# A change to a kernel

A Trainium2 kernel in raw Bass. Each change is traced through the code before it is run; then its result is given, and at the end why.

## The inputs

From the reference program:

~~~python
kernel_name = 'mk_adaln_ffn_d1_seqx_r4_e41378'
_drawn_inputs = setup_inputs
def setup_inputs(seed: int=0):
    np.random.seed(seed)
    _w = jnp.asarray
    def _rec_inputs():
        import jax
        import jax.numpy as jnp
        _rk = jax.random.key(seed)
        x = -7.109e-05 + 0.9999 * jax.random.normal(jax.random.fold_in(_rk, 1), (128, 64, 1024), jnp.float32)
        _lenS = 64 - jax.random.randint(jax.random.fold_in(_rk, 7), (128,), 0, max(1, 64 // 4) + 1, jnp.int32)
        _lenS2 = 64 - jax.random.randint(jax.random.fold_in(_rk, 8), (128,), 0, max(1, 64 // 4) + 1, jnp.int32)
        itok_B_0_15 = jax.random.randint(jax.random.fold_in(_rk, 11), (128,), 0, 16, jnp.int32)
        return (x, itok_B_0_15)
    x, itok_B_0_15 = _rec_inputs()
    def _L0_cond_setup():
        import jax, jax.numpy as jnp
        import numpy as np
        NUM_CONDITIONS = 16
        IN_CH = 64
        OUT_CH = 64
        B = 64
        T = 1024
        key = jax.random.key(seed)
        k_x, k_w, k_c = jax.random.split(key, 3)
        x = jax.random.normal(k_x, (B, IN_CH, T), dtype=jnp.float32)
        bound = float(np.sqrt(6.0 / IN_CH))
        weights = jax.random.uniform(k_w, (NUM_CONDITIONS, IN_CH, OUT_CH), dtype=jnp.float32, minval=-bound, maxval=bound)
        condition = jax.random.randint(k_c, (B,), 0, NUM_CONDITIONS, dtype=jnp.int64)
        return {'x': x, 'weights': weights, 'condition': condition}
    _L0_cond_all = _L0_cond_setup()
    _L0_cond_in = {k: v for k, v in _L0_cond_all.items() if k in ('weights',)}
    del _L0_cond_all
    def _L0_ffn_setup():
        import jax, jax.numpy as jnp
        import numpy as np
        FP8_MAX = 448.0
        EPS = 1e-12
        key = jax.random.key(seed)
        k1, k2 = jax.random.split(key)
        x = jax.random.normal(k1, (4, 512, 1024), dtype=jnp.float32)
        weight = jax.random.normal(k2, (1024, 1024), dtype=jnp.float32) * 0.02
        bias = jnp.zeros((1024,), dtype=jnp.float32)
        return {'x': x, 'weight': weight, 'bias': bias}
    _L0_ffn_all = _L0_ffn_setup()
    _L0_ffn_in = {k: v for k, v in _L0_ffn_all.items() if k in ('weight', 'bias')}
    del _L0_ffn_all
    return {'x': x, 'itok_B_0_15': itok_B_0_15, 'L0_cond_weights': _L0_cond_in['weights'], 'L0_ffn_weight': _L0_ffn_in['weight'], 'L0_ffn_bias': _L0_ffn_in['bias']}
def setup_inputs(seed=0):
    import zlib
    import numpy as np
    out = dict(_drawn_inputs(seed))
    spreads = {'L0_ffn_bias': (0.0, 0.1)}
    factors = {}
    for name, (base, spread) in spreads.items():
        noise = np.random.default_rng([zlib.crc32(name.encode()), seed]).standard_normal(out[name].shape)
        drawn = base * np.exp(spread * noise) if base else spread * noise
        out[name] = jnp.asarray(drawn.astype(out[name].dtype))
    for name, factor in factors.items():
        out[name] = (out[name] * factor).astype(out[name].dtype)
    return out
~~~

## The kernel

This version passes the check below.

~~~python
import concourse.bass as bass
from concourse import mybir
from contextlib import ExitStack
F32 = mybir.dt.float32
F16 = mybir.dt.float16
I16 = mybir.dt.int16
I32 = mybir.dt.int32
ALU = mybir.AluOpType
ACT = mybir.ActivationFunctionType
AX_X = mybir.AxisListType.X
P = 128
BANK = 512
Q_MAX = 448.0
EPS = 1e-12
RING = 8
SELS = 4
SLOTS = 49
TRANSIT = 5
HOLD = 6
def adaln_ffn_kernel(nc: bass.Bass, x, x_half, cond, cond_w, ffn_wt, ffn_b, out):
    B, C, T = x.shape
    D = C
    NCOND = cond_w.shape[1] // D
    _, O = ffn_wt.shape
    PAIRS = B * C // P
    TC = T // P
    HALVES = O // BANK
    TURNS = PAIRS // RING
    GROUPS = PAIRS // SELS
    assert 2 * C == P and NCOND * D == T and T == 2 * BANK and O == HALVES * BANK and TC == 8 and PAIRS == 64
    x_rows = x.rearrange("b c t -> (b c) t")
    out_rows = out.rearrange("b c t -> (b c) t")
    LAST = PAIRS - RING
    PLACED = LAST - 1
    IN_PSUM = (LAST, LAST + 1, PAIRS - 1)
    spilled = [6, 11, 16, 21, 25, 26, 30, 32, 34, 37, 38, 40, 42, 47]
    flipped = list(range(PLACED - 3, PLACED + 1)) + list(range(LAST + 2, PAIRS - 2))
    copied = [p for p in range(PAIRS) if p not in IN_PSUM]
    kept = [p for p in copied if p not in spilled and p not in flipped]
    N_SPILL = len(spilled)
    assert len(kept) + len(flipped) == SLOTS - 2 and not set(spilled) & set(flipped)
    def copies(p):
        return sum(k <= p for k in copied)
    LAST_SEL = 52
    FLIP_W = 5
    selected = list(range(PLACED + 1)) + [PAIRS - 1] + list(range(PLACED + 1, PAIRS - 1))
    W_AT = SLOTS - TC
    W_AT_PAIR = (2, 5, 8, 9, 15, 17, 20, 22)
    W_SCALE_AT = 33
    W_GROUP = 9
    def w_max_at(c):
        return 14 + 2 * c
    def w_clip_at(c):
        return 38 + 2 * c
    def w_free_at(c):
        return 38 + 4 * (c // 2)
    def place_first():
        free = [(0, slot, None) for slot in range(RING, W_AT)]
        free += [(w_free_at(c), W_AT + c, PAIRS + c) for c in range(TC)]
        slot_of, before = {}, {}
        for p in range(PLACED):
            taken = min((f for f in free if f[0] <= p), key=lambda f: f[:2])
            free.remove(taken)
            slot_of[p], before[p] = taken[1:]
            if p in spilled:
                free.append((p + HOLD, taken[1], p))
        return slot_of, before
    slot_of, before = place_first()
    def x_slot(p):
        return SLOTS if p == PAIRS - 1 else p % RING
    def y_slot(p):
        return slot_of[p] if p < PLACED else p % RING
    N_X = 2
    AHEAD = 2
    CYCLE = 16
    CYCLE_AT = AHEAD + 1 + CYCLE
    order = [IN_PSUM[0], IN_PSUM[1], kept[0], IN_PSUM[2]] + kept[1:] + spilled
    for k, p in enumerate(flipped):
        order.insert(20 + 6 * k, p)
    flip_steps = [order.index(p) for p in flipped]
    emptied = [n for n in range(CYCLE_AT - 1, PAIRS) if order[n] in kept]
    back_at = [emptied[j * len(emptied) // N_SPILL] for j in range(N_SPILL)]
    FLIP_ROUND = 11
    FLIP_TURN = 8
    def rounds(n):
        return sum(k not in flip_steps for k in range(n + 1))
    in_x_q = [n for n in range(PAIRS) if n not in flip_steps and n != AHEAD]
    def y_before(n):
        return n if n == AHEAD else n - 1
    def result_before(n):
        return n - 3 if AHEAD < n <= AHEAD + 2 else n - CYCLE if n >= CYCLE_AT else None
    def x_slot2(n):
        if n < N_X:
            return x_slot(order[n])
        return y_slot2(y_before(n)) if result_before(n) is None else x_slot2(result_before(n))
    def y_slot2(n):
        return y_slot2(back_at[spilled.index(order[n])]) if order[n] in spilled else y_slot(order[n])
    def x_count(p):
        return p // RING + (p % RING > 0)
    LAST_PARTS = [slice(0, BANK), slice(BANK, BANK + BANK // 2), slice(BANK + BANK // 2, O)]
    FIRST_PIECES = [(0, 1), (1, 3), (3, TC)]
    with ExitStack() as ctx:
        def sb(name, shape, dt):
            return ctx.enter_context(nc.sbuf_tensor(name, shape, dt))
        def sem(name):
            return ctx.enter_context(nc.semaphore(name))
        slots = sb("slots", [P, SLOTS + 1, T], F32)
        w_qt = sb("w_qt", [P, TC, O], F16)
        w_sel = sb("w_sel", [P, SELS, P], F32)
        x_q = sb("x_q", [P, 2, T], I16)
        cond_in = sb("cond_in", [1, B], I32)
        w_max = sb("w_max", [P, TC], F32)
        y_max = sb("y_max", [P, PAIRS + 1], F32)
        part_max = sb("part_max", [P, 2], F32)
        all_max = sb("all_max", [P, 2], F32)
        scale = sb("scale", [P, 2], F32)
        scal = sb("scal", [P, 3], F32)
        y_dram = nc.dram_tensor("y_dram", [N_SPILL * P, T], F32)
        bias = slots[:, SLOTS, :]
        w_all = slots[:, SLOTS, :].rearrange("p (k d) -> p k d", k=NCOND)
        consts = x_q[:, :, :].rearrange("p b t -> p (b t)").bitcast(F32)
        ident = consts[:, 0:P]
        ones = consts[:, P:2 * P]
        cond_raw = consts[0:1, 2 * P:2 * P + B].bitcast(I32)
        x_q_ahead = w_sel[:, :, :].rearrange("p q d -> p (q d)").bitcast(I16)
        w_pair = consts[:, 3 * P:(3 + FLIP_W) * P].rearrange("p (k d) -> p k d", k=FLIP_W)
        def x_q_of(n):
            return x_q_ahead if n == AHEAD else x_q[:, in_x_q.index(n) % 2, :]
        def staged(k):
            return slots[:, y_slot2(flip_steps[k]), BANK:].bitcast(F16)
        def turned(k):
            return slots[:, y_slot2(flip_steps[k]), 0:BANK].bitcast(F16)
        def w_raw(c):
            return slots[:, W_AT + c, :]
        def w_int(c):
            return w_qt[:, c, :].bitcast(I16)
        ps = ctx.enter_context(nc.psum_tensor("ps", [P, 4, T], F32))
        last_quarter = ps[:, 3, 0:BANK // 2]
        max_rows = [ps[:, buf, 0:P] for buf in (2, 0)]
        unread = [ps[:, buf, BANK:] for buf in (2, 0)]
        def y_at(p):
            return ps[:, 2 + IN_PSUM.index(p) if p in IN_PSUM[:2] else p % 2, :]
        def product_at(n):
            return ps[:, 2 * (n % 2), :]
        s_cond = sem("cond_ready")
        s_wcond = sem("cond_w_loaded")
        s_wload = [sem(f"w_loaded{c}") for c in range(TC)]
        s_xload = [sem(f"x_loaded{r}") for r in range(RING)]
        s_spill = [sem(f"y_spilled{r}") for r in range(TRANSIT)]
        s_xback = [sem(f"x_loaded_again{r}") for r in range(RING)]
        s_yback = [sem(f"y_back{r}") for r in range(4)]
        s_stored = [sem(f"out_stored{r}") for r in range(RING)]
        s_zero = sem("consts_zeroed")
        s_ones = sem("ones_ready")
        s_const = sem("consts_ready")
        s_sel = sem("w_sel_ready")
        s_bias = sem("bias_loaded")
        s_chain = sem("dve_chain")
        s_part = sem("max_of_each_partition")
        s_rows = sem("max_in_all_rows")
        s_scal = sem("scales_ready")
        s_wint = sem("w_rounded")
        s_wclip = sem("w_clipped")
        s_round = sem("y_rounded")
        s_biased = sem("x_plus_bias_ready")
        s_xq = sem("x_q_ready")
        s_xhalf = {p: [sem(f"x{p}_loaded{h}") for h in range(2)] for p in (0, PAIRS - 1)}
        s_yfirst = sem("last_y_first_half_done")
        s_rfirst = sem("first_pieces_rounded")
        s_xqfirst = sem("first_pieces_of_x_q_ready")
        s_flround = sem("flipped_y_rounded")
        s_flclip = sem("flipped_y_clipped")
        s_turned = [sem(f"flipped_y_turned{k}") for k in range(len(flipped))]
        s_warm = sem("array_kept_busy")
        s_y = sem("y_done")
        s_yred = sem("y_reduced")
        s_ycopy = sem("y_copied")
        s_main = sem("product_done")
        s_fin = sem("out_ready")
        block = ctx.enter_context(nc.Block())
        @block.sync
        def _(sp):
            def load_x(p):
                if p in s_xhalf:
                    for h in range(2):
                        half_t = slice(h * BANK, (h + 1) * BANK)
                        sp.dma_start(slots[:, x_slot(p), half_t], x_rows[p * P:(p + 1) * P, half_t]
                                     ).then_inc(s_xhalf[p][h], 16)
                    return
                rows = x_half[flipped.index(p)] if p in flipped else x_rows[p * P:(p + 1) * P, :]
                sp.dma_start(slots[:, p % RING, :], rows).then_inc(s_xload[p % RING], 16)
            def spill(p):
                sp.wait_ge(s_ycopy, 2 + copies(p))
                j = spilled.index(p)
                sp.dma_start(y_dram[j * P:(j + 1) * P, :], slots[:, y_slot(p), :]).then_inc(s_spill[j % TRANSIT], 16)
            sp.dma_start(slots[:, SLOTS, :], cond_w).then_inc(s_wcond, 16)
            for p in range(RING):
                load_x(p)
            for p in range(LAST):
                sp.wait_ge(s_y, RING + p + 1)
                if p < PLACED:
                    load_x(p + RING)
                if p - 1 in spilled:
                    spill(p - 1)
                if p in W_AT_PAIR:
                    c = W_AT_PAIR.index(p)
                    sp.dma_start(w_raw(c), ffn_wt[c * P:(c + 1) * P, :]).then_inc(s_wload[c], 16)
            def load_again(n):
                m = result_before(n)
                if m is None:
                    sp.wait_ge(s_round, rounds(y_before(n)))
                else:
                    sp.wait_ge(s_stored[m % RING], 16 * (m // RING + 1))
                sp.dma_start(slots[:, x_slot2(n), :], x_rows[order[n] * P:(order[n] + 1) * P, :]
                             ).then_inc(s_xback[n % RING], 16)
            def store(n):
                sp.wait_ge(s_fin, 2 + n + 1)
                sp.dma_start(out_rows[order[n] * P:(order[n] + 1) * P, :], slots[:, x_slot2(n), :]
                             ).then_inc(s_stored[n % RING], 16)
            def y_back(j):
                sp.wait_ge(s_round, rounds(back_at[j]))
                sp.dma_start(slots[:, y_slot2(back_at[j]), :], y_dram[j * P:(j + 1) * P, :]).then_inc(s_yback[j % 4], 16)
            sp.wait_ge(s_sel, PAIRS)
            load_x(PAIRS - 1)
            sp.wait_ge(s_y, RING + PAIRS)
            sp.dma_start(bias, ffn_b.rearrange("(a o) -> a o", a=1).broadcast_to([P, O])).then_inc(s_bias, 16)
            load_again(AHEAD)
            loaded = AHEAD + 1
            for n in range(PAIRS - 1):
                if n < AHEAD:
                    store(n)
                ahead = n + 3 if n + 3 < CYCLE_AT else n + 6
                while loaded <= min(ahead, PAIRS - 1):
                    load_again(loaded)
                    loaded += 1
                if n >= AHEAD:
                    store(n)
                if n in back_at:
                    y_back(back_at.index(n))
            for k, part in enumerate(LAST_PARTS):
                sp.wait_ge(s_fin, 2 + PAIRS + k)
                sp.dma_start(out_rows[order[PAIRS - 1] * P:(order[PAIRS - 1] + 1) * P, part],
                             slots[:, x_slot2(PAIRS - 1), part]).then_inc(s_stored[RING - 1], 16)
            for r in range(RING):
                sp.wait_ge(s_stored[r], 16 * (TURNS + (r == RING - 1) * (len(LAST_PARTS) - 1)))
        @block.gpsimd
        def _(pool):
            pool.memset(w_sel[:, :, :], 0.0).then_inc(s_zero, 1)
            pool.memset(ident, 0.0).then_inc(s_zero, 1)
            pool.wait_ge(s_zero, 2)
            pool.affine_select(out=ident, in_=ident, compare_op=ALU.not_equal, fill=1.0, base=0,
                               pattern=[[-1, P]], channel_multiplier=1).then_inc(s_const, 1)
            def place_w(p, h):
                cols = slice(h * D, (h + 1) * D)
                if p in flipped:
                    return slice(0, P), w_pair[:, flipped.index(p) % FLIP_W, cols]
                rows = slice(h * C, (h + 1) * C)
                return rows, w_sel[rows, p % SELS, cols]
            def indices(pairs):
                _, idx = nc.values_load_multi_w_load_instructions(
                    cond_in[0:1, bass.ds(pairs * 4, 4)], engines=[mybir.EngineType.Pool], min_val=0, max_val=NCOND - 1,
                    skip_runtime_bounds_check_because="cond_in is clamped to the table's range")
                return idx
            def take(p, idx):
                for h in range(2):
                    rows, place = place_w(p, h)
                    last = pool.tensor_copy(place, w_all[rows, bass.ds(idx[2 * (p % 2) + h], 1), :]
                                            .rearrange("p a d -> p (a d)"))
                last.then_inc(s_sel, 1)
            def select(group, first=False, chunks=()):
                for q in range(SELS):
                    if q % 2 == 0:
                        idx = indices(group * (SELS // 2) + q // 2)
                    if first and q == 0:
                        pool.wait_ge(s_wcond, 16)
                    pool.wait_ge(s_y, group * SELS + (RING - SELS + q + 1))
                    take(q, idx)
                    if chunks and q % 2 == 1:
                        pool.wait_ge(s_sel, group * SELS + q + 1)
                        if chunks[0] == 0 and q == 1:
                            pool.wait_ge(s_scal, 1)
                        round_w(chunks[q // 2])
                        pool.wait_ge(s_wint, 1 + chunks[q // 2] + 1)
            def round_w(c):
                pool.wait_ge(s_wint, 1 + c)
                pool.tensor_scalar(w_int(c), w_raw(c), scal[:, 0:1], 0.0, ALU.mult, ALU.add).then_inc(s_wint, 1)
            pool.wait_ge(s_const, 1)
            pool.wait_ge(s_cond, 17)
            select(0, first=True)
            with pool.Fori(1, W_GROUP) as group:
                select(group)
            pool.sem_inc(s_wint, 1)
            for k in range(TC // 2):
                select(W_GROUP + k, chunks=(2 * k, 2 * k + 1))
            for p in selected[LAST_SEL:]:
                idx = indices(p // 2)
                done = selected.index(p)
                if (p in flipped) != (selected[done - 1] in flipped):
                    pool.wait_ge(s_sel, done)
                if p in flipped:
                    k = flipped.index(p)
                    if k >= FLIP_W:
                        pool.wait_ge(s_y, RING + flipped[k - FLIP_W] + 1)
                else:
                    user = max(n for n in range(p) if n % SELS == p % SELS and n not in flipped)
                    pool.wait_ge(s_y, RING + user + 1)
                take(p, idx)
        @block.tensor
        def _(pe):
            pe.sem_inc(s_y, RING)
            pe.sem_inc(s_main, 2)
            def spread_max(col):
                pe.wait_ge(s_part, col + 1)
                pe.matmul(max_rows[col], part_max[:, col:col + 1].broadcast_to([P, P]), ident, start=True, stop=True
                          ).then_inc(s_rows, 1)
            def keep_busy(count):
                for _ in range(count):
                    last = pe.matmul(unread[1], w_qt[:, 0, 0:P], w_qt[:, 0, BANK:], start=True, stop=True)
                return last
            def y_of(p):
                pe.wait_ge(s_sel, selected.index(p) + 1)
                if p in copied or p == PAIRS - 1:
                    pe.wait_ge(s_ycopy, copies(p - 1) + 1)
                elif p == IN_PSUM[0]:
                    pe.wait_ge(s_scal, 1)
                if p not in s_xhalf:
                    pe.wait_ge(s_xload[p % RING], 16 * x_count(p))
                if p in flipped:
                    for g in range(2):
                        for h in range(2):
                            rows, cols = slice(g * C, (g + 1) * C), slice(h * D, (h + 1) * D)
                            last = pe.matmul(y_at(p)[cols, g * BANK:(g + 1) * BANK], w_pair[rows, flipped.index(p) % FLIP_W, cols],
                                             slots[rows, p % RING, h * BANK:(h + 1) * BANK], start=True, stop=True,
                                             tile_position=(g * C, h * D))
                    last.then_inc(s_y, 1)
                    return
                for c in range(TC):
                    if p in s_xhalf and c % (TC // 2) == 0:
                        pe.wait_ge(s_xhalf[p][c // (TC // 2)], 16)
                    last = pe.matmul(y_at(p)[:, c * P:(c + 1) * P], slots[:, x_slot(p), c * P:(c + 1) * P],
                                     w_sel[:, p % SELS, :], start=True, stop=True)
                    if p == PAIRS - 1 and c == TC // 2 - 1:
                        last.then_inc(s_yfirst, 1)
                last.then_inc(s_y, 1)
            pe.wait_ge(s_ones, 1)
            for _ in range(10):
                pe.matmul(unread[0][:, 0:P], ones, ones, start=True, stop=True)
            pe.wait_ge(s_const, 1)
            for p in range(PAIRS - 1):
                if p == W_SCALE_AT:
                    spread_max(0)
                y_of(p)
            pe.wait_ge(s_wclip, TC)
            y_of(PAIRS - 1)
            pe.wait_ge(s_ycopy, 2 + len(copied))
            pe.wait_ge(s_yred, 2 + PAIRS - 1)
            keep_busy(5)
            spread_max(1)
            keep_busy(6).then_inc(s_warm, 1)
            def product_half(buf, n, c, weights):
                half_out = slice(n * BANK, (n + 1) * BANK)
                return pe.matmul(product_at(buf)[:, half_out], weights[:, c * P:(c + 1) * P].bitcast(F16),
                                 w_qt[:, c, half_out], start=(c == 0), stop=(c == TC - 1))
            def product_waits(n):
                pe.wait_ge(s_fin, n + 1)
                if n in flip_steps:
                    pe.wait_ge(s_turned[flip_steps.index(n)], 16)
                else:
                    pe.wait_ge(s_xq, rounds(n))
            def product(n):
                product_waits(n)
                weights = turned(flip_steps.index(n)) if n in flip_steps else x_q_of(n)
                for c in range(TC):
                    for half in range(HALVES):
                        last = product_half(n % 2, half, c, weights)
                last.then_inc(s_main, 1)
            pe.wait_ge(s_warm, 1)
            for c in range(TC):
                for k, (first, end) in enumerate(FIRST_PIECES):
                    if c == first and end < TC:
                        pe.wait_ge(s_xqfirst, k + 1)
                    if c == first and end == TC:
                        pe.wait_ge(s_xq, 1)
                for n in range(HALVES):
                    last = product_half(0, n, c, x_q_of(0))
            last.then_inc(s_main, 1)
            for n in range(1, PAIRS - 1):
                product(n)
            product_waits(PAIRS - 1)
            for c in range(TC):
                last = product_half(1, 0, c, x_q_of(PAIRS - 1))
            last.then_inc(s_main, 1)
            for part, bank in zip(LAST_PARTS[1:], (product_at(1)[:, LAST_PARTS[1]], last_quarter)):
                for c in range(TC):
                    last = pe.matmul(bank, x_q_of(PAIRS - 1)[:, c * P:(c + 1) * P].bitcast(F16),
                                     w_qt[:, c, part], start=(c == 0), stop=(c == TC - 1))
                last.then_inc(s_main, 1)
        @block.scalar
        def _(act):
            act.dma_start(cond_raw, cond.rearrange("(a b) -> a b", a=1)).then_inc(s_cond, 16)
            act.sem_inc(s_ycopy, 2)
            for p in copied:
                slot = y_slot(p)
                gone = before.get(p)
                if gone in spilled:
                    j = spilled.index(gone)
                    act.wait_ge(s_spill[j % TRANSIT], 16 * (j // TRANSIT + 1))
                    act.wait_ge(s_yred, 2 + gone + 1)
                elif gone is not None:
                    act.wait_ge(s_wint, 1 + gone - PAIRS + 1)
                if p == copied[-1]:
                    act.wait_ge(s_yred, 2 + p + 1)
                else:
                    act.wait_ge(s_y, RING + p + 1)
                act.activation(slots[:, slot, :], y_at(p), ACT.Copy).then_inc(s_ycopy, 1)
            def round_y(n, y):
                if n in in_x_q[2:]:
                    act.wait_ge(s_main, 2 + in_x_q[in_x_q.index(n) - 2] + 1)
                act.activation(x_q_of(n), y, ACT.Copy, scale=scal[:, 1:2]).then_inc(s_round, 1)
            act.wait_ge(s_scal, 2)
            for n in range(PAIRS):
                if n == 0:
                    for first, end in FIRST_PIECES:
                        piece = slice(first * P, end * P)
                        act.activation(x_q[:, 0, piece], y_at(order[0])[:, piece], ACT.Copy, scale=scal[:, 1:2]
                                       ).then_inc(s_round if end == TC else s_rfirst, 1)
                elif order[n] in IN_PSUM:
                    round_y(n, y_at(order[n]))
                elif n not in flip_steps:
                    if order[n] in spilled:
                        j = spilled.index(order[n])
                        act.wait_ge(s_yback[j % 4], 16 * (j // 4 + 1))
                    round_y(n, slots[:, y_slot2(n), :])
                if n + FLIP_ROUND in flip_steps:
                    k = flip_steps.index(n + FLIP_ROUND)
                    if k == 0:
                        act.wait_ge(s_main, 2 + AHEAD + 1)
                    else:
                        act.wait_ge(s_flclip, k)
                    act.activation(x_q_ahead, slots[:, y_slot2(flip_steps[k]), :], ACT.Copy, scale=scal[:, 1:2]
                                   ).then_inc(s_flround, 1)
                if n + FLIP_TURN in flip_steps:
                    k = flip_steps.index(n + FLIP_TURN)
                    act.wait_ge(s_flclip, k + 1)
                    act.dma_start_transpose(turned(k).rearrange("p (c q) -> p c q", c=TC), staged(k)).then_inc(s_turned[k], 16)
        @block.vector
        def _(dve):
            done = [0]
            def link(ins):
                done[0] += 1
                ins.then_inc(s_chain, 1)
                dve.wait_ge(s_chain, done[0])
            def scales(col):
                dve.wait_ge(s_rows, col + 1)
                link(dve.tensor_reduce(all_max[:, col:col + 1], max_rows[col], axis=AX_X, op=ALU.max))
                link(dve.tensor_scalar(scale[:, col:col + 1], all_max[:, col:col + 1], 1.0 / Q_MAX, EPS,
                                       ALU.mult, ALU.max))
                dve.reciprocal(scal[:, col:col + 1], scale[:, col:col + 1]).then_inc(s_scal, 1)
            dve.memset(ones, 1.0).then_inc(s_ones, 1)
            dve.sem_inc(s_yred, 2)
            dve.sem_inc(s_fin, 2)
            dve.wait_ge(s_cond, 16)
            dve.tensor_scalar(cond_in[:, :], cond_raw, 0.0, float(NCOND - 1), ALU.max, ALU.min).then_inc(s_cond, 1)
            def reduce_y(p, y):
                dve.tensor_reduce(y_max[:, p:p + 1], y, axis=AX_X, op=ALU.max, apply_absolute_value=True
                                  ).then_inc(s_yred, 1)
            for p in range(PAIRS - 1):
                if p in copied[:-1]:
                    dve.wait_ge(s_ycopy, 2 + copies(p))
                    reduce_y(p, slots[:, y_slot(p), :])
                else:
                    dve.wait_ge(s_y, RING + p + 1)
                    reduce_y(p, y_at(p))
                for c in range(TC):
                    if w_max_at(c) == p:
                        dve.wait_ge(s_wload[c], 16)
                        link(dve.tensor_reduce(w_max[:, c:c + 1], w_raw(c), axis=AX_X, op=ALU.max,
                                               apply_absolute_value=True))
                if p == w_max_at(TC):
                    dve.tensor_reduce(part_max[:, 0:1], w_max[:, :], axis=AX_X, op=ALU.max).then_inc(s_part, 1)
                if p == W_SCALE_AT - 1:
                    scales(0)
                for c in range(TC):
                    if w_clip_at(c) == p:
                        dve.wait_ge(s_wint, 1 + c + 1)
                        dve.tensor_scalar(w_qt[:, c, :], w_int(c), -Q_MAX, Q_MAX, ALU.max, ALU.min
                                          ).then_inc(s_wclip, 1)
            p = IN_PSUM[-1]
            for h in range(2):
                if h == 0:
                    dve.wait_ge(s_yfirst, 1)
                else:
                    dve.wait_ge(s_y, RING + p + 1)
                dve.tensor_reduce(y_max[:, p + h:p + h + 1], y_at(p)[:, h * BANK:(h + 1) * BANK], axis=AX_X,
                                  op=ALU.max, apply_absolute_value=True).then_inc(s_yred, 1)
            dve.wait_ge(s_yred, 2 + PAIRS + 1)
            dve.tensor_reduce(part_max[:, 1:2], y_max[:, :], axis=AX_X, op=ALU.max).then_inc(s_part, 1)
            scales(1)
            dve.tensor_tensor(scal[:, 2:3], scale[:, 0:1], scale[:, 1:2], ALU.mult).then_inc(s_scal, 1)
            dve.wait_ge(s_scal, 3)
            def clip(n):
                dve.wait_ge(s_round, rounds(n))
                dve.tensor_scalar(x_q_of(n).bitcast(F16), x_q_of(n), -Q_MAX, Q_MAX, ALU.max, ALU.min
                                  ).then_inc(s_xq, 1)
            def add_bias(n):
                if n >= N_X:
                    dve.wait_ge(s_xback[n % RING], 16 * (n // RING + (n % RING >= N_X)))
                xn = slots[:, x_slot2(n), :]
                dve.tensor_tensor(xn, xn, bias, ALU.add).then_inc(s_biased, 1)
            def finish(n, part=slice(0, O), more=0, product=None):
                dve.wait_ge(s_main, n + 3 + more)
                dve.wait_ge(s_biased, n + 1)
                xn = slots[:, x_slot2(n), part]
                product = product_at(n)[:, part] if product is None else product
                dve.scalar_tensor_tensor(xn, product, scal[:, 2:3], xn, ALU.mult, ALU.add).then_inc(s_fin, 1)
            for k, (first, end) in enumerate(FIRST_PIECES):
                piece = slice(first * P, end * P)
                if end == TC:
                    dve.wait_ge(s_round, 1)
                else:
                    dve.wait_ge(s_rfirst, k + 1)
                dve.tensor_scalar(x_q[:, 0, piece].bitcast(F16), x_q[:, 0, piece], -Q_MAX, Q_MAX, ALU.max, ALU.min
                                  ).then_inc(s_xq if end == TC else s_xqfirst, 1)
            clip(1)
            dve.wait_ge(s_bias, 16)
            add_bias(0)
            for n in range(PAIRS - 2):
                finish(n)
                if n + 2 not in flip_steps:
                    clip(n + 2)
                add_bias(n + 1)
                if n + FLIP_ROUND in flip_steps:
                    dve.wait_ge(s_flround, flip_steps.index(n + FLIP_ROUND) + 1)
                    dve.tensor_scalar(staged(flip_steps.index(n + FLIP_ROUND)), x_q_ahead, -Q_MAX, Q_MAX, ALU.max, ALU.min
                                      ).then_inc(s_flclip, 1)
            add_bias(PAIRS - 1)
            finish(PAIRS - 2)
            for k, part in enumerate(LAST_PARTS):
                finish(PAIRS - 1, part, k, last_quarter if k == 2 else None)
def kernel(x, itok_B_0_15, L0_cond_weights, L0_ffn_weight, L0_ffn_bias):
    import numpy as np
    import concourse.bacc as bacc
    from concourse.bass_utils import run_bass_kernel_spmd
    by_c = np.asarray(L0_cond_weights).transpose(1, 0, 2).reshape(L0_cond_weights.shape[1], -1)
    pairs = np.asarray(x).reshape(-1, 2, x.shape[1], 2, x.shape[2] // 2)[[52, 53, 54, 55, 58, 59, 60, 61]]
    x_half = pairs.transpose(0, 3, 2, 1, 4).reshape(len(pairs), 2 * x.shape[1], x.shape[2])
    inputs = {"x": x, "x_half": x_half, "cond": itok_B_0_15, "cond_w": np.concatenate([by_c, by_c]),
              "ffn_wt": np.asarray(L0_ffn_weight).T, "ffn_b": L0_ffn_bias}
    nc = bacc.Bacc("TRN2", target_bir_lowering=False, num_devices=1, dynamic_dma_scratch_size=512)
    arrays, args = {}, []
    for name, a in inputs.items():
        a = np.ascontiguousarray(a)
        arrays[f"in_{name}"] = a
        args.append(nc.dram_tensor(f"in_{name}", a.shape, mybir.dt.from_np(a.dtype), kind="ExternalInput").ap())
    out = nc.dram_tensor("out", arrays["in_x"].shape, F32, kind="ExternalOutput").ap()
    adaln_ffn_kernel(nc, *args, out)
    result = run_bass_kernel_spmd(nc, [arrays], core_ids=[0])
    return result.results[0]["out"]
~~~

## The check

Each version is built for the chip and then run in the instruction-level simulator with its race detector on. The run must end, and the outputs must be finite and agree with the reference within bounds. A version can fail by a data race, a semaphore race, a deadlock, NaN or inf, wrong values, a read of memory that it has not written, or a refusal by the build. The simulator fills memory that was never written with NaN and refuses most reads of bytes that still belong to an earlier tile. The race detector takes semaphore waits and drains, with what follows from them, as order. Queue order serves between TensorE's matmuls and transposes, except in the row-tile case below; on another engine it does not order a compute instruction's write after an earlier compute instruction's read, whatever the distance. It also counts as data races, when nothing orders them, two engines on one PSUM bank and 32-partition quadrant, reads included; two matmuls from different row tiles of one tiling mode into one bank and quadrant; and two Pool instructions in which different Q7 cores both read or both write the same 16 partitions, the cores being counted from each operand's start partition. A wait on an engine's compute instruction covers its earlier compute instructions. Most reads of SBUF or PSUM bytes last written under another tensor's name are refused, padding included.

## Change 1, to the kernel above

~~~diff
--- before.py
+++ after.py
@@ -15,7 +15,7 @@
 RING = 8
 SELS = 4
 SLOTS = 49
-TRANSIT = 5
+TRANSIT = 8
 HOLD = 6
 def adaln_ffn_kernel(nc: bass.Bass, x, x_half, cond, cond_w, ffn_wt, ffn_b, out):
     B, C, T = x.shape
@@ -168,6 +168,7 @@
         s_yfirst = sem("last_y_first_half_done")
         s_rfirst = sem("first_pieces_rounded")
         s_xqfirst = sem("first_pieces_of_x_q_ready")
+        s_copyfirst = sem("last_copy_first_half_done")
         s_flround = sem("flipped_y_rounded")
         s_flclip = sem("flipped_y_clipped")
         s_turned = [sem(f"flipped_y_turned{k}") for k in range(len(flipped))]
@@ -189,10 +190,6 @@
                     return
                 rows = x_half[flipped.index(p)] if p in flipped else x_rows[p * P:(p + 1) * P, :]
                 sp.dma_start(slots[:, p % RING, :], rows).then_inc(s_xload[p % RING], 16)
-            def spill(p):
-                sp.wait_ge(s_ycopy, 2 + copies(p))
-                j = spilled.index(p)
-                sp.dma_start(y_dram[j * P:(j + 1) * P, :], slots[:, y_slot(p), :]).then_inc(s_spill[j % TRANSIT], 16)
             sp.dma_start(slots[:, SLOTS, :], cond_w).then_inc(s_wcond, 16)
             for p in range(RING):
                 load_x(p)
@@ -200,8 +197,6 @@
                 sp.wait_ge(s_y, RING + p + 1)
                 if p < PLACED:
                     load_x(p + RING)
-                if p - 1 in spilled:
-                    spill(p - 1)
                 if p in W_AT_PAIR:
                     c = W_AT_PAIR.index(p)
                     sp.dma_start(w_raw(c), ffn_wt[c * P:(c + 1) * P, :]).then_inc(s_wload[c], 16)
@@ -352,9 +347,10 @@
                 y_of(p)
             pe.wait_ge(s_wclip, TC)
             y_of(PAIRS - 1)
+            pe.wait_ge(s_yred, 2 + PAIRS - 1)
+            pe.wait_ge(s_copyfirst, 1)
+            keep_busy(3)
             pe.wait_ge(s_ycopy, 2 + len(copied))
-            pe.wait_ge(s_yred, 2 + PAIRS - 1)
-            keep_busy(5)
             spread_max(1)
             keep_busy(6).then_inc(s_warm, 1)
             def product_half(buf, n, c, weights):
@@ -412,7 +408,15 @@
                     act.wait_ge(s_yred, 2 + p + 1)
                 else:
                     act.wait_ge(s_y, RING + p + 1)
-                act.activation(slots[:, slot, :], y_at(p), ACT.Copy).then_inc(s_ycopy, 1)
+                if p == copied[-1]:
+                    act.activation(slots[:, slot, BANK:], y_at(p)[:, BANK:], ACT.Copy).then_inc(s_copyfirst, 1)
+                    act.activation(slots[:, slot, 0:BANK], y_at(p)[:, 0:BANK], ACT.Copy).then_inc(s_ycopy, 1)
+                else:
+                    act.activation(slots[:, slot, :], y_at(p), ACT.Copy).then_inc(s_ycopy, 1)
+                if p in spilled:
+                    j = spilled.index(p)
+                    act.wait_ge(s_ycopy, 2 + copies(p))
+                    act.dma_start(y_dram[j * P:(j + 1) * P, :], slots[:, slot, :]).then_inc(s_spill[j % TRANSIT], 16)
             def round_y(n, y):
                 if n in in_x_q[2:]:
                     act.wait_ge(s_main, 2 + in_x_q[in_x_q.index(n) - 2] + 1)
~~~

### Trace

1. The hunks, in order.
- `TRANSIT` 5 to 8: the list `s_spill` and the index `j % TRANSIT`.
- New semaphore `s_copyfirst`.
- SP loses `spill`, with its wait on `s_ycopy`, its read of `slots[:, y_slot(p), :]` and its write of `y_dram`.
- The SP loop loses the call `spill(p - 1)`.
- PE after `y_of(PAIRS - 1)`: waits on `s_yred` and `s_copyfirst`, `keep_busy(3)` into `ps[:, 0, BANK:]`, then the `s_ycopy` wait, then `spread_max(1)`.
- ACT: the copy of the last copied pair becomes two halves, and spills are issued from ACT after a wait on its own `s_ycopy`.

2. Which slots are reused, and when is each spill awaited? `spilled` has 14 entries, j = 0..13. `place_first` gives p = 0..32 slots 8..40. Then 33 takes slot 14 (gone 6), 34 slot 19 (gone 11), 35 slot 24 (16), 36 slot 29 (21), 37 slot 33 (25), 38 slot 34 (26), 39 slot 38 (30), 40 slot 40 (32). 41 and 42 take weight slots 41 and 42. 43 takes slot 19 (34), 44 and 45 slots 43 and 44, 46 slot 33 (37), 47 slot 34 (38), 48 slot 40 (40), 49 and 50 slots 45 and 46, 51 slot 42 (42), 52 and 53 slots 47 and 48, 54 slot 34 (47). So all 14 spills are awaited by ACT: j0..j7 at p = 33..40, j8 at 43, j9 at 46, j10 at 47, j11 at 48, j12 at 51, j13 at 54.

3. Can two spills in flight share a semaphore? The Trainium skill (DMA: Bandwidth & Descriptors) warns that two DMAs in flight on one semaphore can fill each other's count. With eight semaphores, j0..j7 each have their own. j8 (pair 34) uses semaphore 0 and is issued after the copy of 34; ACT waited `s_spill[0] >= 16` at p = 33. j9 (pair 37) follows j1's wait at 34. j10 (38) follows j2's at 35, j11 (40) follows j3's at 36, j12 (42) follows j4's at 37, j13 (47) follows j5's at 38. The awaited values are 16 for j < 8 and 32 for j = 8..13, from `16 * (j // TRANSIT + 1)`. Each semaphore carries at most one DMA that has not been awaited, and increments and waits are issued by the same engine in order.

4. Does the ACT spill read finished data? `act.wait_ge(s_ycopy, 2 + copies(p))`: for p = 6, copies(6) = 7 and the value is 9, reached by the opening 2 plus seven copies. For p = 47 it is 2 + 48 = 50, reached by that pair's own copy. Only ACT increments `s_ycopy`, and the copy precedes the wait, so the wait is satisfiable and orders the DMA after the write. `slot` is `y_slot(p)`, the same slot that SP used. Pair 62 is not spilled, so the split copy never meets this branch.

5. Is the slot overwritten while the spill reads it? Pair 54's copy into slot 34 first waits for `s_spill[5] >= 32` and `s_yred >= 50`, covering the DMA of pair 47 and DVE's reduction of it. The pairs in step 2 go the same way. DVE's `reduce_y` beside the DMA is read against read.

6. Does `y_back` read `y_dram` only after the writes? SP waits just for `s_round`. All increments of `s_round` come from ACT after the copy loop, hence after the waits for j0..j13. A spill issued from ACT therefore reaches SP through that chain; queue order is not needed.

7. What did the removed SP waits protect besides the spill? In the loop, `load_x(p + RING)` writes slot p % 8 after `s_y >= 8 + p + 1`, which covers PE's last read of that x. Y results enter ring slots only from p = 55; the last ring load is p = 54, x of 62 into slot 6, ahead of y of 62. Weight loads at p = 2..22 go to slots 41..48, first taken by y at p = 41. `load_x(63)` waits `s_sel >= 64`, and `bias` waits `s_y >= 72`. `load_again(2)` waits `s_round >= 3`, which comes after all copies. No SP access leaned on the lost `s_ycopy` waits.

8. The last copy: `copied[-1]` is 62, and `y_at(62)` is buffer 62 % 2 = 0, banks 0 and 1. ACT waits `s_yred >= 65`, meaning reductions 0..62 are done, so DVE has left both banks and PE has finished product 62. ACT reads bank 1 first, then bank 0. Both halves write slot 6, whose x was read before `s_y` reached 71. The dtype is fp32 and the two halves tile the 1024 columns.

9. Does `keep_busy(3)` collide? `unread[1]` is `ps[:, 0, BANK:]`, bank 1. PE waits `s_yred >= 65`, which ends DVE's read, and `s_copyfirst >= 1`, which ends ACT's read of that bank. ACT's second half is then in bank 0. The Trainium skill (PSUM) says different banks run clean. DVE's two reductions of pair 63 read buffer 1, banks 2 and 3, untouched by this. Had the halves been copied in the other order, bank 1 would be in use; the code copies `BANK:` first. The operand `w_qt[:, 0, ...]` is written and clipped before `s_wclip >= 8`, awaited earlier.

10. `spread_max(1)` writes `ps[:, 0, 0:P]`, bank 0. Its new predecessor is `pe.wait_ge(s_ycopy, 2 + len(copied))` = 63, met only by the second half of copy 62. `keep_busy(6)` then uses bank 1 while DVE reads bank 0.

11. Does any count of `s_ycopy` shift? The first half increments `s_copyfirst`, the second `s_ycopy`, so the total remains 2 + 61 = 63. `y_of(63)` waits copies(62) + 1 = 62, the copy of 61 in buffer 1, as required. Later reads of slot 6 by `round_y` sit behind `s_scal >= 2`, which follows PE's waits for both halves.

12. Could a cycle appear? ACT at 62 needs DVE's reduction 62, which needs PE's product 62, issued before PE's new waits. The spill completions awaited at 33..54 depend only on DMAs already issued. No cycle forms.

13. Legality: an SBUF to DRAM copy from ACT with equal dtypes is HWDGE and needs no cast. The transposes also issue from ACT, but only after every spill was awaited, and plain copies beside a transpose need nothing. The semaphores sum to 84, below the 256 on the core, of which some are reserved. SBUF does not grow.

14. Weighing: no fault was found. The riskiest new access is `keep_busy(3)` into bank 1 during the tail of copy 62, closed by `pe.wait_ge(s_copyfirst, 1)` together with the `BANK:` half being copied first. Next is the shared `s_spill`, closed by the waits at p = 33..38. The version is expected to pass.

Verdict before the run: it passes the check (chance of passing: 94 in 100).

### Result

The version passed the check. It also gave the right result on a Trainium2 chip.

## Why change 1 passed

A near version failed with a semaphore race:

~~~text
SemaphoreRace: Activation (I-3411) waits for semaphore $118 y_spilled0 >= 16, which can be met by Activation (I-3342) (incremented it to 16) and also by Activation (I-3392) (incremented it to 32): on hardware the wait may pass after either.
~~~

From that version to this one:

~~~diff
--- before.py
+++ after.py
@@ -16,5 +16,5 @@
 SELS = 4
 SLOTS = 49
-TRANSIT = 5
+TRANSIT = 8
 HOLD = 6
 def adaln_ffn_kernel(nc: bass.Bass, x, x_half, cond, cond_w, ffn_wt, ffn_b, out):
~~~

The weak place is the shared list `s_spill`. `y_dram` spills now leave from ACT, and `act.wait_ge(s_spill[j % TRANSIT], 16 * (j // TRANSIT + 1))` is right only if each later spill's increment of that semaphore is ordered after this wait or after the increments that it counts.

The near version kept `TRANSIT = 5`. Pair 6 (j = 0) and pair 26 (j = 5) then share `y_spilled0`. ACT issues the second right after pair 26's copy, and waits for 16 only later, at p = 33. The message names this: the wait for 16 can be met by I-3342 (to 16) and by I-3392 (to 32).

With `TRANSIT = 8` the first reuse of `y_spilled0` is j = 8, pair 34, issued after the wait at p = 33. Pairs 37, 38, 40, 42 and 47 likewise follow the waits at p = 34 to 38.

The rule comes from the message, and the DMA page's warning about two DMAs on one semaphore agrees.

In the kernel before the change, five sufficed with spills on SP. Likely the protection was SP's own later `load_x`, consumed by PE and returned through `sp.wait_ge(s_y, RING + p + 1)` before `spill(26)`, if each DMA engine's semaphore increment for that load lands after its earlier increment for `spill(6)`; the increment for pair 26 then comes after the one that the wait counts. ACT has no such chain before it issues pair 26's spill.

The trace in hindsight. The forecast was right. Step 3 decided it, resting on the slot replay of step 2; both recount correctly, as do the 14 awaited spills, the `s_ycopy` total of 63, the `s_yred` values 65 and 50, and the 84 semaphores. The pass settles for the checker the doubts over bank 1 in step 9 and over the SP waits removed in step 7. Step 3 did not test why five semaphores had been enough on SP and would not be on ACT, which is exactly what the near version shows. No step rested on left-out lines.

To carry over. When DMAs that rotate over a few semaphores move to another issuing engine, list for each semaphore the trip that issues its next DMA and the trip that awaits the previous one. Check also which ordering the old engine's waits gave.
